# A change to a kernel

A Trainium2 kernel in raw Bass. Each change is traced through the code before it is run; then its result is given, and at the end why.

## The inputs

From the reference program:

~~~python
kernel_name = 'mk_conv_attn_hybrid_d2_conv_nchw512_r4_dbc99f'
~~~

The reference program's inputs, by name, type and shape:

~~~text
x: float32 [16, 128, 28, 28]
L0_conv_dw_w: float32 [128, 1, 3, 3]
L0_conv_dw_b: float32 [128]
L0_conv_bn1_g: float32 [128]
L0_conv_bn1_b: float32 [128]
L0_conv_bn1_m: float32 [128]
L0_conv_bn1_v: float32 [128]
L0_conv_pw_w: float32 [128, 128, 1, 1]
L0_conv_pw_b: float32 [128]
L0_conv_bn2_g: float32 [128]
L0_conv_bn2_b: float32 [128]
L0_conv_bn2_m: float32 [128]
L0_conv_bn2_v: float32 [128]
L1_attn_Wq: float32 [128, 128]
L1_attn_Wk: float32 [128, 128]
L1_attn_Wv: float32 [128, 128]
L1_ffn_Wr: float32 [128, 8]
L1_ffn_W1: float32 [8, 128, 512]
L1_ffn_b1: float32 [8, 512]
L1_ffn_W2: float32 [8, 512, 128]
L1_ffn_b2: float32 [8, 128]
~~~

## The kernel

This version passes the check below. Parts that the changes do not touch are left out, as marked.

~~~python
from contextlib import ExitStack
import concourse.bass as bass
from concourse import mybir
F32 = mybir.dt.float32
F16 = mybir.dt.float16
BF16 = mybir.dt.bfloat16
I32 = mybir.dt.int32
U32 = mybir.dt.uint32
ALU = mybir.AluOpType
ACT = mybir.ActivationFunctionType
AX = mybir.AxisListType
P = 128
IMAGES, SIDE = 16, 28
L = SIDE * SIDE
HALF = L // 2
TOKENS = IMAGES * L
TT, NT = 112, 7
PAD = SIDE + 2
TAPS = 9
PARTS, GROUP_CHANNELS = 4, 32
PLANE = PAD * PAD
EPS = 1e-5
BELOW_QK = 0.25 - 2.0 ** -26
GROUP = 4
DW_THRESH, PW_THRESH = 4.0, 0.001
V_THRESH = 0.3
E, HID = 8, 512
FC = HID // P
WSCALE = 64.0
TILE = 256
REGION = TOKENS + TILE
TILES = (2 * TOKENS + E * (TILE - 1)) // TILE
LEAST_TILES = 2 * TOKENS // TILE
XROWS = E * REGION + (TILES - LEAST_TILES + 1) * TILE
ROW = 2 * P + 6
SKIP = 1.0e6
MAXT = TOKENS // TILE + 1
BANK = 512
DEEP = 4
# ... lines 40 to 46 stand in the diff
SUM_DEEP, SUM_AHEAD = 4, 2
# ... lines 48 to 57 stand in the diff
WEIGHTS_AT = {1: (0, 1, 2, 3), 2: (4, 5), 3: (6, 7)}
FIRST_WEIGHTS = 4
HIGH_AT = {2: (0, 1, 2, 3), 3: (4, 5), 4: (6, 7)}
HIGH_OF = {n: k for k, ns in HIGH_AT.items() for n in ns}
LOADS_AT = {0: (0, 1, 2, 3), 1: (4, 5), 2: (6, 7)}
SPARE_AT = 4
CHANNEL_PARAMETERS = ("dw_b", "pw_b", "bn1_g", "bn1_b", "bn1_m", "bn1_v", "bn2_g", "bn2_b", "bn2_m", "bn2_v")
GN = 2 * NT
LOGITS = NT * P
NORMS = 2 * NT + 1
STEPS = IMAGES + 3
OVER_FIRST = (IMAGES * L - 2 * E * HID) // L
assert max(WEIGHTS_AT) < OVER_FIRST + 3 < 10
LOOP_FROM, LOOP_TO = 10, IMAGES - 2
SUM_PARTS = 7
DVE_STEPS = {"x": 4, "norm": 7, "z": 15}
def build(nc, a, out):
    xs16 = nc.dram_tensor("dispatched_rows", (XROWS, ROW), F16, kind="Internal").ap()
    xs = xs16.bitcast(U32)
    ys = nc.dram_tensor("expert_rows", (2 * TOKENS, P), F32, kind="Internal").ap()
    planes = nc.dram_tensor("conv_planes", (2, 2, P, PLANE), F16, kind="Internal").ap()
    x_img = a["x"].rearrange("b c h w -> b c (h w)")
    out_img = out.rearrange("b c h w -> b c (h w)")
    with ExitStack() as ctx:
        def sb(name, shape, dt):
            return ctx.enter_context(nc.sbuf_tensor(name, shape, dt))
        def sem(name):
            return ctx.enter_context(nc.semaphore(name))
        psum = [ctx.enter_context(nc.psum_tensor(f"pair_{n}", [P, 2 * BANK], F32)) for n in "abcd"]
        pa, pb, pc, pd = psum
        ident = sb("ident", [P, P], F32)
        ident16 = sb("ident16", [P, P], F16)
        group_avg = sb("group_avg", [P, P], F32)
        before = sb("before", [P, P], BF16)
        table_warm = sb("table_warm", [P, 1], F32)
        ones = sb("ones", [P, P], BF16)
        causal = sb("causal", [P, TT], BF16)
        w_t = sb("w_t", [P, 4, P], F32)
        chan = sb("chan", [P, 10], F32)
        dw_w = sb("dw_w", [P, PARTS, TAPS], F32)
        dw64 = sb("dw64", [P, PARTS, TAPS], F32)
        dw16 = sb("dw16", [P, PARTS, TAPS], F16)
        same = sb("same", [P, GROUP_CHANNELS], F32)
        bn = sb("bn", [P, 2, 8], F32)
        wr = sb("wr", [P, E], F32)
        wr_c = sb("wr_c", [P, E], F32)
        avg_all = sb("avg_all", [P, P], F32)
        w1 = sb("w1", [P, 2, E * HID], F16)
        w2 = sb("w2", [P, 2, E * HID], F16)
        b2 = sb("b2", [P, E * P], F16)
        b2_tmp = sb("b2_tmp", [1, 2, E * P], F16)
        two_rows = sb("two_rows", [P, P], F16)
        below_qk = sb("below_qk", [P, 1], F32)
        xb_x1 = sb("xb_x1", [P, 4 * L], F32)
        xb = xb_x1[:, 0:2 * L].rearrange("p (u l) -> p u l", u=2)
        x1 = xb_x1[:, 2 * L:4 * L].rearrange("p (u l) -> p u l", u=2)
        pad_words = PLANE + PARTS * PLANE
        conv_y = sb("conv_y", [P, pad_words + 3 * L], F32)
        plane = conv_y[:, 0:PLANE].bitcast(F16).rearrange("p (n c) -> p n c", n=2)
        padx = plane.rearrange("p n (h w) -> p n h w", h=PAD)
        stacked = conv_y[:, PLANE:pad_words].bitcast(F16).rearrange("p (u g c) -> p u g c", u=2, g=PARTS)
        stacked_rows = stacked.rearrange("p u g (h w) -> p u g h w", h=PAD)
        xn64 = conv_y[:, pad_words:pad_words + L]
        h1 = conv_y[:, pad_words + L:pad_words + 2 * L]
        h2 = conv_y[:, pad_words + 2 * L:pad_words + 3 * L]
        gs = sb("gs", [P, 32], F32)
        gst = sb("gst", [P, 12], F32)
        pw_masked = sb("pw_masked", [P, P], F32)
        st = sb("st", [TT, 2 * NT * 6], F32)
        ln = sb("ln", [TT, 5, 2 * NT], F32)
        var = sb("var", [P, NORMS], F32)
        root = sb("root", [P, NORMS], F32)
        newt = sb("newt", [P, 2, NORMS], F32)
        rstd = sb("rstd", [P, NORMS], F32)
        shift = sb("shift", [P, NORMS], F32)
        p1_area = sb("p1_area", [P, FETCHED * 2 * NT * P], F32)
        taken = [0]
        def part(words):
            taken[0] += words
            assert taken[0] <= FETCHED * 2 * NT * P, taken
# ... lines 138 to 147 left out
        t2_all = sb("t2_all", [P, IMAGES * L], F32)
        staged = t2_all[:, IMAGES * L - 2 * E * HID:IMAGES * L].rearrange("p (n e h) -> p n e h", n=2, e=E)
# ... lines 150 to 192 left out
        S = {n: sem(n) for n in (
# ... lines 194 to 201 left out
            "t2t_ready", "logit_read", "xn2_ready", "hi_ready", "lo_ready", "chosen_ready", "rank_ready", "rank_read",
# ... lines 203 to 214 left out
        PAIRS = IMAGES // 2
        def some(value):
            return not (isinstance(value, int) and value <= 0)
        class Step:
            def __init__(self, k, j, u, held=False):
                self.k, self.j, self.u, self.held = k, j, u, held
            def image(self, d):
                if isinstance(self.k, int) and not 0 <= self.k - d < IMAGES:
                    return None
                if isinstance(self.k, int) and self.held != (d == 4 and self.k - d >= HELD):
# ... lines 225 to 238 left out
        def weights_of(step):
            return WEIGHTS_AT.get(step.k, ()) if isinstance(step.k, int) else ()
        def table(engine, entries, t, count, most):
            if isinstance(t, int):
# ... lines 243 to 256 left out
        def _(sp):
# ... lines 258 to 302 left out
            def body(step):
# ... lines 304 to 306 left out
                if step.image(3):
                    i, _, u = step.image(3)
                    sp.wait_ge(S["t2_ready"], i + 1)
                    if isinstance(i, int) and i == OVER_FIRST:
                        sp.wait_ge(S["w_lo_ready"], 2 * E)
                    sp.dma_start(t2_all[:, bass.ds(i * L, L)], t2[:, u, :]).then_inc(S[f"t2_kept_{u}"], 16)
                    if not isinstance(i, int) or i + 2 < IMAGES:
# ... lines 314 to 317 left out
                if step.image(0) and (not isinstance(step.k, int) or step.k + 2 < IMAGES):
# ... lines 319 to 324 left out
                if isinstance(step.k, int):
# ... lines 326 to 351 left out
            y_img = ys.rearrange("(b p r) d -> b p (r d)", b=IMAGES, p=TT)
# ... lines 353 to 363 left out
            for t in range(AHEAD, TILES):
                if PADS_AT <= t < PADS_AT + E:
                    place_pad(t - PADS_AT)
# ... lines 367 to 382 left out
            for i in range(EARLY_IMAGES, IMAGES):
                load_y(i)
        @block.gpsimd
        def _(pool):
# ... lines 387 to 470 left out
            for t in range(TILES):
                for i in range(HELD, IMAGES):
                    at = HELD_AT[i - HELD] + 8
# ... lines 474 to 479 left out
        def _(pe):
# ... lines 481 to 513 left out
                    gate(f"stacked_{u}", 64 * j + 64)
                for tap in range(first, end):
                    ky, kx = tap // 3, tap % 3
                    for h in range(2):
                        for g in range(PARTS):
                            last = T.matmul(pa[g * GROUP_CHANNELS:(g + 1) * GROUP_CHANNELS, h * BANK:h * BANK + HALF], tap_w[:, g, tap, :],
                                            stacked_rows[:, u, g, ky + 14 * h:ky + 14 * h + 14, kx:kx + SIDE],
                                            start=(tap == 0), stop=(tap == TAPS - 1), tile_position=(0, g * GROUP_CHANNELS))
                if end == TAPS:
                    last.then_inc(S["conv_ready"], 1)
            def pointwise(step, i):
                if len(weights_of(step)) == 2:
                    pe.wait_ge(S["w_centred"], weights_of(step)[-1] + 1)
                if step.image(4):
                    pe.wait_ge(S["xn2_ready"], i - 2)
                pe.wait_ge(S["pwm_ready"], i + 1)
                pe.wait_ge(S["h1_ready"], i + 1)
                for h in range(2):
                    last = T.matmul(pd[:, h * BANK:h * BANK + HALF], pw_masked[:], h1[:, h * HALF:(h + 1) * HALF], start=True, stop=True)
                last.then_inc(S["pw_ready"], 1)
            def turn_x1(step, i, u):
                if isinstance(i, int) and i == 0:
                    pe.wait_ge(S["w_centred"], FIRST_WEIGHTS)
                if some(i):
                    pe.wait_ge(S["sq_ready"], i)
                pe.wait_ge(S["x1_ready"], i + 1)
                for t in range(NT):
                    last = T.transpose(pb[0:TT, t * P:(t + 1) * P], x1[:, u, t * TT:(t + 1) * TT], ident[:])
                last.then_inc(S["t1_ready"], 1)
            def turn_xn(i):
                pe.wait_ge(S["xn1_ready"], i + 1)
                for t in range(NT):
                    last = T.transpose(pb[:, t * P:t * P + TT], xn[:, t, :], ident[0:TT, 0:TT])
                last.then_inc(S["xnt_ready"], 1)
            def project(pair, w, ready):
                for c0, c1 in ((0, BANK), (BANK, L)):
                    last = T.matmul(pair[:, c0:c1], w_t[:, w, :], xt[:, c0:c1], start=True, stop=True)
                last.then_inc(S[ready], 1)
            def queries(step, i):
                if step.image(4):
                    pe.wait_ge(S["rank_read"], i - 1)
                pe.wait_ge(S["xt_ready"], i + 1)
                project(pb, 0, "q_ready")
            def keys(step, i):
                if step.image(1):
                    pe.wait_ge(S["h1_ready"], i + 2)
                project(pa, 1, "k_ready")
            def values(i):
                if some(i):
                    pe.wait_ge(S["t2_ready"], i)
                pe.wait_ge(S["xt_ready"], i + 1)
                for t in range(NT):
                    last = T.matmul(pc[0:TT, t * P:(t + 1) * P], xt[:, t * TT:(t + 1) * TT], w_t[:, 2, :], start=True, stop=True)
                last.then_inc(S["v_ready"], 1)
            def scores(step, i, ts):
                for t in ts:
                    width = L - t * TT
                    if t == 0:
                        pe.wait_ge(S["sk_ready"], i + 1)
                        pe.wait_ge(S["sq_ready"], i + 1)
                    if t == 1:
                        pe.wait_ge(S["sv_ready"], i + 1)
                        if step.image(0):
                            pe.wait_ge(S["gvar_ready"], i + 4)
                    if 2 <= t < 6:
                        pe.wait_ge(S["seen_ready"], i * NT + t - 1)
                    if t == 6:
                        pe.wait_ge(S["seen_ready"], i * NT + t)
                    for c0 in range(0, width, BANK):
                        c1 = min(c0 + BANK, width)
                        last = T.matmul(score_pair(t)[0:TT, c0:c1], sk[:, t * TT:(t + 1) * TT], sq[:, t * TT + c0:t * TT + c1], start=True, stop=True)
                    last.then_inc(S["score_ready"], 1)
            def attend(i):
                pe.wait_ge(S["tri_ready"], i + 1)
                pe.wait_ge(S["sv_ready"], i + 1)
                for h in range(2):
                    tiles = [t for t in range(NT) if t * TT < (h + 1) * HALF]
                    for t in tiles:
                        l0 = max(t * TT, h * HALF)
                        last = T.matmul(pc[:, h * BANK + l0 - h * HALF:h * BANK + HALF], sv[:, t * P:(t + 1) * P],
# ... lines 594 to 599 stand in the diff
                    T.transpose(pd[0:TT, t * P:(t + 1) * P], t2[:, u, t * TT:(t + 1) * TT], ident[:])
            def logits(u):
                for t in range(NT):
                    last = T.matmul(pd[0:TT, LOGITS + t * E:LOGITS + (t + 1) * E], t2[:, u, t * TT:(t + 1) * TT], wr_c[:], start=True, stop=True)
                last.then_inc(S["t2t_ready"], 1)
            def rank(i, pair):
                pe.wait_ge(S["chosen_ready"], i + 1)
                T.matmul(pair[:, 0:(NT + 1) * E], before[0:TT, :], chosen[:, :], start=True, stop=False)
                for t in range(NT):
                    n_after = NT - t
                    last = T.matmul(pair[:, (t + 1) * E:(NT + 1) * E].rearrange("p (t e) -> p t e", e=E), ones[0:TT, :],
                                    chosen[:, t * E:(t + 1) * E].rearrange("p (k e) -> p k e", k=1).broadcast_to([TT, n_after, E]),
                                    start=False, stop=(t == NT - 1))
                last.then_inc(S["rank_ready"], 1)
            def body(step):
                norm, cnv, add, att, moe = (step.image(d) for d in range(5))
                if norm:
                    if isinstance(step.k, int) and step.k == 2:
                        pe.wait_ge(S["w_centred"], FIRST_WEIGHTS)
                    group_mean(norm[0])
                if isinstance(step.k, int) and step.k == 0:
                    turn_weights()
                if moe:
                    turn_t2(moe[0], moe[2])
                    logits(moe[2])
                if att:
                    scores(step, att[0], (0, 1))
                if add:
                    turn_x1(step, add[0], add[2])
                if att:
                    scores(step, att[0], (2, 3, 4, 5))
                if cnv:
                    conv(step, *cnv, 0, 2)
                if att:
                    scores(step, att[0], (6,))
                if cnv:
                    conv(step, *cnv, 2, 7)
                if att:
                    attend(att[0])
                if len(weights_of(step)) == 2:
                    weight_means(weights_of(step), step.k)
                if add:
                    turn_xn(add[0])
                if cnv:
                    conv(step, *cnv, 7, 9)
                if len(weights_of(step)) == 4:
                    weight_means(weights_of(step)[:2], step.k)
                if add:
                    values(add[0])
                if moe:
                    rank(moe[0], pb)
                if add:
                    keys(step, add[0])
                if cnv:
                    pointwise(step, cnv[0])
                if len(weights_of(step)) == 4:
                    weight_means(weights_of(step)[2:], step.k)
                if add:
                    queries(step, add[0])
            steps(pe, body)
            def held_t2(i):
                pe.wait_ge(S["h2_ready"], IMAGES)
                pe.wait_ge(S["rank_read"], i)
                pe.wait_ge(S["xn2_ready"], i)
                pe.wait_ge(S["t2_ready"], i + 1)
                for t in range(NT):
                    T.transpose(pa[0:TT, t * P:(t + 1) * P], t2[:, i % 2, t * TT:(t + 1) * TT], ident[:])
                for t in range(NT):
                    last = T.matmul(pa[0:TT, LOGITS + t * E:LOGITS + (t + 1) * E], t2[:, i % 2, t * TT:(t + 1) * TT], wr_c[:], start=True, stop=True)
                last.then_inc(S["t2t_ready"], 1)
            pe.wait_ge(S["tables_early"], 1)
            pe.wait_ge(S["b2_moved"], 32)
            pe.wait_ge(S["w_lo_ready"], 2 * E)
            pe.wait_ge(S["rank_read"], HELD)
            pe.wait_ge(S["xn2_ready"], HELD)
            def hidden(t):
                w0 = experts[t] * HID
                hp, slot = (pb, pc)[t % 2], t % DEEP
                if some(2 * (t - 1)):
                    pe.wait_ge(S["g_ready"], 2 * (t - 1))
# ... lines 680 to 707 left out
            pe.wait_ge(S["t2_ready"], IMAGES)
            hidden(1)
            for t in range(TILES):
                for i in range(HELD, IMAGES):
                    if t == HELD_AT[i - HELD]:
                        held_t2(i)
                    if t == HELD_AT[i - HELD] + 8:
                        pe.wait_ge(S["xn2_ready"], i + 1)
# ... lines 716 to 728 left out
            for i in range(IMAGES):
                turn_sum(i)
        @block.scalar
        def _(act):
# ... lines 733 to 747 left out
            def high_plane(i):
                if some(16 * i):
                    act.wait_ge(S["plane_out"], 16 * i)
                elif isinstance(i, int):
# ... lines 752 to 755 left out
            def first_relu(i):
                if isinstance(i, int) and i == 0:
# ... lines 758 to 791 left out
            def high_rows(i, j, u):
                if some(16 * 2 * NT * j):
                    act.wait_ge(S[f"sent_{u}"], 16 * 2 * NT * j)
                act.wait_ge(S["xn2_ready"], i + 1)
# ... lines 796 to 804 left out
            def body(step):
# ... lines 806 to 821 left out
                if isinstance(step.k, int) and step.k == 0:
# ... lines 823 to 827 left out
                if moe:
                    if some(moe[0]):
                        act.wait_ge(S["lo_ready"], moe[0])
                    norm_rows(xf, pd, NT, range(NT), "xn2_ready", P - 1)
                    high_rows(*moe)
                for n in HIGH_AT.get(step.k, ()) if isinstance(step.k, int) else ():
# ... lines 834 to 864 left out
            for t in range(TILES):
                for i in range(HELD, IMAGES):
                    at = HELD_AT[i - HELD]
# ... lines 868 to 872 left out
                    if at + 4 <= t < at + 8:
                        norm_rows(xf, pa, NT, range(2 * (t - at - 4), min(2 * (t - at - 3), NT)), "xn2_ready", P - 1)
# ... lines 875 to 882 left out
            for i in range(IMAGES):
                act.wait_ge(S["o_ready"], i + 1)
                act.dma_start(out_img[i], o[:, i % SUM_DEEP, :]).then_inc(S[f"out_{i % SUM_DEEP}"], 16)
            for u in range(SUM_DEEP):
                act.wait_ge(S[f"out_{u}"], 16 * IMAGES // SUM_DEEP)
        @block.vector
        def _(dve):
# ... lines 890 to 1081 left out
            def body(step):
                norm, cnv, add, att, moe = (step.image(d) for d in range(5))
                following = step.image(-1) if not isinstance(step.k, int) or step.k + 1 < IMAGES else None
# ... lines 1085 to 1099 left out
                if isinstance(step.k, int) and step.k == 0:
# ... lines 1101 to 1115 left out
                if isinstance(step.k, int) and step.k == 1:
# ... lines 1117 to 1122 left out
                for n in HIGH_AT.get(step.k, ()) if isinstance(step.k, int) else ():
# ... lines 1124 to 1134 left out
                if isinstance(step.k, int) and step.k == EARLY_IMAGES + 3:
                    keep_early()
                if isinstance(step.k, int) and step.k == EARLY_IMAGES + 4:
# ... lines 1138 to 1246 left out
            for t in range(TILES):
                for i in range(HELD, IMAGES):
                    at, step = HELD_AT[i - HELD], held_step(i)
# ... lines 1250 to 1263 left out
                if LATE_TABLES_AT <= t < LATE_TABLES_AT + LATE_PARTS:
                    late_tables(t - LATE_TABLES_AT)
# ... lines 1266 to 1289 left out
            for i in range(IMAGES):
                if i + SUM_AHEAD < IMAGES:
# ... lines 1292 to 1311 left out
~~~

## The check

Each version is built for the chip and then run in the instruction-level simulator with its race detector on. The run must end, and the outputs must be finite and agree with the reference within bounds. A version can fail by a data race, a semaphore race, a deadlock, NaN or inf, wrong values, a read of memory that it has not written, or a refusal by the build. The simulator fills memory that was never written with NaN and refuses most reads of bytes that still belong to an earlier tile.

## Change 1, to the kernel above

~~~diff
--- before.py
+++ after.py
@@ -40,7 +40,7 @@
 EARLY_IMAGES = 13
 EARLY = -(-(2 * EARLY_IMAGES * L - E * (TILE - 1)) // TILE)
 LATE = TILES - EARLY
-HELD = IMAGES - 2
+HELD = IMAGES - 1
 AHEAD = 4
 KNOWN = -(-((2 * EARLY_IMAGES * L + E * (TILE - 1)) // TILE + 1) // DEEP) * DEEP
 FETCHED, ROW_BUFFERS = 6, 8
@@ -48,10 +48,10 @@
 STORE_BATCHES = 4
 TAKE = 16
 STORE_DEEP = STORE_BATCHES * DEEP
-HELD_AT = (0, 12)
-LATE_TABLES_AT = 26
+HELD_AT = (0,)
+LATE_TABLES_AT = 14
 LATE_PARTS = 6
-PADS_AT = 44
+PADS_AT = 30
 POOL_CONSTS, FIRST_CONSTS = 31, 5
 W_LOADS = 16
 GELU_HALF = FC // 2
@@ -594,6 +594,8 @@
                                         seen[:, t * L + l0:t * L + (h + 1) * HALF], start=(t == 0), stop=(t == tiles[-1]))
                 last.then_inc(S["att_ready"], 1)
             def turn_t2(i, u):
+                if isinstance(i, int) and i >= IMAGES - 2:
+                    pe.wait_ge(S["xn2_ready"], i)
                 pe.wait_ge(S["h2_ready"], min(i + 3, IMAGES) if isinstance(i, int) else i + 3)
                 pe.wait_ge(S["t2_ready"], i + 1)
                 for t in range(NT):
~~~

### Trace

1. The diff, in order.
- `HELD` 14 → 15: moves image 14's router stage (d = 4) into normal step 18; touches `pd`, `pb`, `xf` and the counters `t2t_ready`, `xn2_ready`, `chosen_ready`, `rank_read`.
- `HELD_AT` (0, 12) → (0,), `LATE_TABLES_AT` 26 → 14, `PADS_AT` 44 → 30: trip numbers in the tile loop.
- `turn_t2`: a PE wait on `xn2_ready` for images 14 and up, before `pd` is written.

2. Which stages run? `STEPS` = 19, so k = 0..18. `self.held != (d == 4 and self.k - d >= HELD)` at k = 18, d = 4 is False != (14 >= 15), so the stage survives. Step 18 now has att = 15 and moe = 14, with no norm, cnv or add. A held step for image 15 has k = 19 and 15 >= 15. Every `range(HELD, IMAGES)` is just 15, and `HELD_AT[0]` exists. Image 14 is routed once, image 15 once.

3. Is `pd` free at step 18? In a middle trip, k = 8: moe = 4, cnv = 7; `pointwise` has `pe.wait_ge(S["xn2_ready"], i - 2)`, that is 5, so image 4's norm has left `pd`; then `h2_ready` guards the next `turn_t2`. At k = 17 there is no cnv, so `turn_t2(13)` fills `pd` and nothing in `pointwise` drains it. At k = 18 `turn_t2(14)` would otherwise rely on `h2_ready` 16, already met at step 16's convolution. The added wait gives `xn2_ready` >= 14, which image 13's `norm_rows(xf, pd, ...)` raises. It closes the ScalarE reads.

4. VectorE also reads `pd`, for logits at column 896 on. PE passed `rank(13, pb)` in step 17, which waits for `chosen_ready` 14; the choice depends on those logits. The row statistics precede the normalised rows behind `xn2_ready` 14. Both readers are behind PE before it writes. The Trainium skill's PSUM page makes a bank × quadrant overlap of two engines an error, so this matters.

5. Can the new wait lock? It needs ScalarE's step-17 moe. In ordinary steps PE's `pointwise` waits for that step's own xn2 within the step, so it cannot need later PE work. `t2_ready` 15 comes from attention 14 in step 17, already issued by PE. No cycle.

6. Is `pb` free for `rank(14, pb)`? Its last writer is `queries(15)` at step 17, after `rank_read` >= 14. `scores` at step 18, t = 0, waits for `sq_ready` 16, which drains those queries, and PE runs it before `rank`. The guard lies ahead of the write.

7. `pa` and `pc` at step 18: scores and attention of 15 as before; the moe stage uses neither. Afterwards PE waits `rank_read` 15 and `xn2_ready` 15, so `hidden(0)` in `pb` and later uses of `pd` follow image 14. `held_t2(15)` at t = 0 writes `pa` after `t2_ready` 16; attention passed `tri_ready` 16 first, so the score reads are over.

8. SBUF: `xf` is rewritten by ScalarE after `lo_ready` >= 14. The send buffer for image 14 (j = 7, u = 0) waits in `high_rows` for `sent_0` >= 16·14·7 = 1568, seven even images. Image 14's increments follow that wait, so an earlier threshold cannot be met by them. `t2` parity: 14 in half 0, 15 in half 1, no image 16.

9. Tile trips. Held image 15: ScalarE normalises at t = 4..7, PE waits for xn2 at t = 8. Late tables run at 14..19; the old offset was 26 − 12 = 14, so it is equal. `EARLY` = ceil(18344/256) = 72 and trip 20 is far below. The pads start ten trips after the last table trip, formerly twelve.

10. Does the shorter gap hurt? SP at t = 30 would need table work of VectorE trip 19, whose tiles SP issued long before; a wait cannot circle back. The body of `place_pad` and its waits are left out. Pads run 30..37, still before tile 72.

11. `keep_early` at k = 16 follows image 12's stage and the k = 17 block follows it; the change moves neither. The VectorE lines mixing att and moe without add at k = 18 are left out; held steps already run moe without add, and step 17 runs att with moe.

12. Weighing: the riskiest new access is `turn_t2(14)` overwriting `pd`, and `pe.wait_ge(S["xn2_ready"], i)` together with `rank(13)`'s `chosen_ready` closes it. No printed fault remains; the residue is unseen VectorE and SP lines. The forecast is a pass.

Verdict before the run: it passes the check (chance of passing: 77 in 100).

### Result

The version passed the check. It also gave the right result on a Trainium2 chip.

## Why change 1 passed

A near version failed with a data race:

~~~text
PsumBankConflict: PSUM bank conflict (core 0): PE WRITE(pair_d) and the earlier Activation READ(pair_d) both use PSUM bank 6, partitions 0-31, and nothing orders them: the earlier instruction is Activation instruction #481 and engine PE is only synchronized with Activation instructions through #477.
Prior Instruction I-18480 : ACT Activation out=[dt.float32@p1_area_set+2064:[[10752, 112], [1, 127]]] in=[dt.float32@pair_d_set+384:[[1024, 112], [1, 127]], dt.float32@shift_set+10:[[15, 112], [1, 1]], dt.float32@rstd_set+10:[[15, 112], [1, 1]], 0] func=ActivationFunctionType.Identity 
[cut]
~~~

From that version to this one:

~~~diff
--- before.py
+++ after.py
@@ -595,4 +595,6 @@
                 last.then_inc(S["att_ready"], 1)
             def turn_t2(i, u):
+                if isinstance(i, int) and i >= IMAGES - 2:
+                    pe.wait_ge(S["xn2_ready"], i)
                 pe.wait_ge(S["h2_ready"], min(i + 3, IMAGES) if isinstance(i, int) else i + 3)
                 pe.wait_ge(S["t2_ready"], i + 1)
~~~

The weak place is `pd`. With `HELD` = 15, image 14 takes the ordinary stage at k = 18, so `turn_t2(14)` transposes into `pd` one step after `turn_t2(13)` filled it. In earlier steps `pointwise` stands between two such writes with `pe.wait_ge(S["xn2_ready"], i - 2)`. Its last call is at k = 16, where it asks for 13 and so covers image 12 only. `h2_ready` is capped at 16, which image 15's convolution meets, and says nothing about ScalarE reading image 13.

The added `pe.wait_ge(S["xn2_ready"], i)` asks for 14, so image 13's normalisation has finished. The near version differs by those lines alone. Its message names a PE write of `pair_d` against a ScalarE `Identity` read at `pair_d_set+384`, with `shift_set+10`: tile 3, since 3·128 = 384 and 7 + 3 = 10. PE was ordered only through #477, the read being #481. The message gives no image. The added lines act only at image 14 and end the conflict, and PE's only write to that bank between there and `pe.wait_ge(S["xn2_ready"], HELD)` is `turn_t2(14)`. The read is image 13's, since PE had waited for image 12's in `pointwise` at k = 16.

The deciding rule is in the message and on the PSUM page: two engines may not meet, unordered, in one bank and quadrant. In the kernel before the change, image 14 went through `held_t2` into `pa`, after `pe.wait_ge(S["xn2_ready"], HELD)`, so this write did not exist.

The trace in hindsight. Step 3 decided it: no `pointwise` runs at k = 17, and the new wait replaces its drain of `pd`.

Step 9 is false at "the pads start ten trips after the last table trip, formerly twelve". The last table trip is 19 and the pads start at 30, eleven later; before, 31 and 44, thirteen later.

Steps 4, 8, 10 and 11 rest partly on left-out lines: VectorE's reads of `pd`, the sends, `place_pad`, and where `keep_early` stands within k = 16. Step 6 does not see `score_pair`. The pass settles for the checker that the shorter gap to the pads and a k = 18 with att and moe but no add are sound; the chip run gave the right result too.

To carry over. When a change moves one more item from a special tail path into the regular pipeline, check the last steps for a stage that has already ended but whose wait used to free the PSUM pair for its next write.
